# A change to a kernel

A Trainium2 kernel in raw Bass. Each change is traced through the code before it is run; then its result is given, and at the end why.

## The inputs

The reference program's inputs, by name, type and shape:

~~~text
x: float32 [100000, 32]
src: int32 [25000]
dst: int32 [25000]
edge_attr_10: float32 [25000, 10]
edge_attr_3: float32 [25000, 3]
edge_weight: float32 [25000]
L0_gnn_W1: float32 [10, 16]
L0_gnn_W2: float32 [16, 896]
L1_gnn_Wq: float32 [4, 32, 32]
L1_gnn_Wk: float32 [4, 32, 32]
L1_gnn_Wv: float32 [4, 32, 32]
L1_gnn_Wout: float32 [32, 32]
~~~

## The kernel

This version passes the check below. Parts that the changes do not touch are left out, as marked.

~~~python
import numpy as np
import concourse.bass as bass
from concourse import mybir
# ... lines 4 to 9 stand in the diff
P = 128
FEAT = 32
EMB = 10
HID = 16
MOUT = 8
HEADS = 4
EPS = 1e-5
TANH_GAIN = 1.593
PW_S = 0.17677669529663687
PW_V = 0.25
BIG = float(1 << 20)
FAR = 1.0e30
def build_gnn(nc, x, src, dst, attr10, attr3, weight, W1, W2, Wq, Wk, Wv, Wout, out):
    N = x.shape[0]
    E = src.shape[0]
    T = -(-E // P)
    T = -(-T // 28) * 28
    TAIL = E - (P - 1) * T
    assert 0 < TAIL <= T and T % 28 == 0
    GA = 7
    NGA = T // GA
    ITA = NGA // 2
    GB = 4
# ... lines 33 to 41 stand in the diff
    DREM = N - P * RPP
    assert 0 < DLAST < DR and DREM <= P and NGA % 2 == 0
    agg = nc.dram_tensor("agg_rows", [N, FEAT], F32, kind="Internal").ap()
    ctx = ExitStack()
    with ctx:
        def sb(name, shape, dt=F32):
            return ctx.enter_context(nc.sbuf_tensor(name, shape, dt))
        def pb(name, cols=512):
            return ctx.enter_context(nc.psum_tensor(name, [P, cols], F32))
        def sem(name):
            return ctx.enter_context(nc.semaphore(name))
        idx = sb("idx", [P, 2, T + 28], I32)
# ... lines 54 to 58 left out
        dstf = sb("dstf", [P, T])
        same = sb("same", [P, T + 1])
# ... lines 61 to 64 left out
        msg = sb("msg", [P, T, FEAT])
        run = sb("run", [P, T + 1, FEAT])
        back = sb("back", [P, T, FEAT])
        x1d = xsd[:, :, 1, :]
        h1d = msg
# ... lines 70 to 81 stand in the diff
        taken_a = {0: 0, 1: 0}
        def in_a(layer, *dims):
            n, at = int(np.prod(dims)), taken_a[layer]
            taken_a[layer] += n
            assert taken_a[layer] <= 4 * HEADS * T
            v = area_a[:, at:at + n]
            names = "abc"[:len(dims)]
            return v.rearrange(f"p ({' '.join(names)}) -> p {' '.join(names)}", **dict(zip(names, dims))) \
                if len(dims) > 1 else v
        emb = in_a(0, T, EMB)
        unit = in_a(0, T, 3)
        wn = in_a(0, T)
        score = in_a(1, HEADS, T)
# ... lines 95 to 101 stand in the diff
            n, at = int(np.prod(dims)), taken_b[layer]
            taken_b[layer] += n
            assert taken_b[layer] <= AREA, taken_b
            v = area_b[0:parts, at:at + n]
            names = "abcd"[:len(dims)]
            return v.rearrange(f"p ({' '.join(names)}) -> p {' '.join(names)}", **dict(zip(names, dims))) \
                if len(dims) > 1 else v
        raw = in_b(0, 2, GA, 2, FEAT)
# ... lines 110 to 124 stand in the diff
        q1s = in_b(1, NSB, GB, FEAT)
        h1s = in_b(1, NSB, GB, FEAT)
        hprod = in_b(1, GB, HEADS, FEAT)
        h1d_blk = in_b(1, P)
        h1dT = in_b(1, P)
        ytmp = in_b(1, GB, FEAT)
        yfirst = in_b(1, GB, FEAT)
        first_far = in_b(1, T)
        last_far = in_b(1, T)
# ... lines 134 to 137 left out
        idx_ring = sb("idx_ring", [P, 2, 2, GA], I32)
# ... lines 139 to 141 left out
        row_ring = sb("row_ring", [P, 2, GA, FEAT])
        NST = 2 * GA + DR
        stat = sb("stat", [P, 4, NST])
# ... lines 145 to 153 left out
        ends = sb("ends", [P, 2, FEAT])
        endT = sb("endT", [FEAT, 2, P])
# ... lines 156 to 163 stand in the diff
        wtop = T * FEAT
        wqk = msg_flat[:, wtop - 96:wtop].rearrange("p (a f) -> p a f", a=3)
# ... lines 166 to 169 left out
        turnA = pb("turnA")
        turnB = pb("turnB")
        tens = [pb("tens0", 1024), pb("tens1", 1024)]
        spare = pb("spare")
        s_pad = sem("pads_set")
        s_edges = sem("edges_loaded")
# ... lines 176 to 182 stand in the diff
        s_gsb = sem("folded_weights_on_sbuf")
        s_gbd = sem("block_weights_loaded")
        s_flags = sem("partition_flags_ready")
        s_id0 = sem("identity_zeroed")
# ... lines 187 to 193 stand in the diff
        s_cross = sem("crossing_flags_ready")
        s_crossT = sem("crossing_flags_turned")
        s_istg = sem("indices_staged")
# ... lines 197 to 199 left out
        s_rawa = sem("raw_read_by_scalar")
        s_cen = sem("centred")
# ... lines 202 to 208 stand in the diff
        s_hps = sem("hidden_product_ready")
        s_hid = sem("hidden_ready")
        s_turn = sem("channels_turned")
        s_turned = sem("turned_channels_on_sbuf")
        s_tens = sem("tensor_product_ready")
        s_tfree = sem("tensor_product_read")
        s_outs = sem("outputs_summed")
        s_tanh = sem("gates_ready")
        s_run = sem("running_sums_ready")
# ... lines 218 to 261 left out
        s_hold = {e: sem(f"held_{e}") for e in ("act", "dve", "pe", "pool", "sp")}
        def hold(eng, name, *waits):
            for s, v in waits:
                eng.wait_ge(s, v)
            eng.sem_inc(s_hold[name], 1)
        def full(ap, dims):
            return ap.to_broadcast(dims)
# ... lines 269 to 276 left out
            eng.dma_start(dest[P - 1:P, 0:TAIL * w], v).then_inc(s, 16)
            return 48
# ... lines 279 to 285 stand in the diff
            edge_loads(sp, dst_i[:, :], dst, s_edges)
            edge_loads(sp, idx[:, 0, :], src, s_edges)
            border = dst[0:(P - 1) * T].rearrange("(p n) -> p n", n=T)[:, T - 1:T]
            sp.dma_start(edge_i[1:P, 0:1], border, allow_slow_non_contiguous=True).then_inc(s_edges, 16)
            border = dst[T:(P - 1) * T].rearrange("(p n) -> p n", n=T)[:, 0:1]
            sp.dma_start(edge_i[0:P - 2, 1:2], border, allow_slow_non_contiguous=True).then_inc(s_edges, 16)
            sp.dma_start(edge_i[P - 2:P - 1, 1:2],
                         dst[(P - 1) * T:(P - 1) * T + 1].rearrange("(p n) -> p n", n=1)).then_inc(s_edges, 16)
            edge_loads(sp, unit[:, :, :].rearrange("p t c -> p (t c)"), attr3, s_feat)
            edge_loads(sp, wn, weight, s_feat)
            edge_loads(sp, emb[:, :, :].rearrange("p t c -> p (t c)"), attr10, s_feat)
# ... lines 297 to 301 left out
                return ap[:, bass.ds(g * (DR * FEAT), n * FEAT)]
            def slot(b, n):
# ... lines 304 to 309 stand in the diff
            sp.dma_start(agg[ZC * P * ZR:ZC * P * ZR + P * ZREST, :].rearrange("(p a) f -> p (a f)", p=P),
                         zeros[:, 0:ZREST * FEAT]).then_inc(s_zfill, 16)
            sp.dma_start(agg[N - ZREM:N, :], zeros[0:ZREM, 0:FEAT]).then_inc(s_zfill, 16)
            def store(g, b, n):
                hold(sp, "sp", (s_ddone, g + 1))
                sp.dma_start(chunk(orows, g, n), slot(b, n)).then_inc(s_dst, 16)
            with sp.Fori(0, ITA - 2) as i:
                for b in range(2):
                    g = i * 2 + b
                    store(g, b, DR)
                    hold(sp, "sp", (s_dst, (g + 1) * 16))
                    sp.dma_start(slot(b, DR), chunk(xrows, g + 2, DR)).then_inc(s_xl[b], 16)
            store(NGA - 4, 0, DR)
            sp.wait_ge(s_dst, (NGA - 3) * 16)
            sp.dma_start(slot(0, DR), chunk(xrows, NGA - 2, DR)).then_inc(s_xl[0], 16)
            store(NGA - 3, 1, DR)
            sp.wait_ge(s_dst, (NGA - 2) * 16)
            sp.dma_start(slot(1, DLAST), chunk(xrows, NGA - 1, DLAST)).then_inc(s_xl[1], 16)
            sp.dma_start(xin[0:DREM, 1, DLAST, :], x[P * RPP:N, :]).then_inc(s_xl[1], 16)
            store(NGA - 2, 0, DR)
            store(NGA - 1, 1, DLAST)
            sp.dma_start(out[P * RPP:N, :], xin[0:DREM, 1, DLAST, :]).then_inc(s_dst, 16)
            sp.wait_ge(s_dst, (NGA + 1) * 16)
        @block.gpsimd
        def _(pool):
            nc.gpsimd.memset(ident[:], 0.0).then_inc(s_id0, 1)
# ... lines 336 to 341 stand in the diff
                    for side in range(2):
                        nc.gpsimd.indirect_dma_start(
                            raw[:, b, t, side, :], None, x,
                            bass.IndirectOffsetOnAxis(ap=idx_ring[:, b, side, t:t + 1], axis=0)
                        ).then_inc(s_gath[b], 16)
            def scatters(g, b):
                hold(pool, "pool", (s_rows, g + 1))
                for t in range(GA):
                    nc.gpsimd.indirect_dma_start(
                        agg, bass.IndirectOffsetOnAxis(ap=sidx_ring[:, b, t:t + 1], axis=0),
                        row_ring[:, b, t, :], None, bounds_check=N - 1, oob_is_err=False
                    ).then_inc(s_scat, 16)
            def scattered(g):
                pool.wait_ge(s_scat, (g + 1) * (16 * GA))
                pool.sem_inc(s_rfree, 1)
            pool.sem_inc(s_rfree, 2)
# ... lines 358 to 383 left out
            pool.wait_ge(s_dst, (NGA + 1) * 16)
            pool.sem_inc(s_ofree, NSB)
            def out_scatters(i, first):
                for s in range(NSB):
                    k = i * NSB + s
                    if not first:
                        pool.wait_ge(s_osc[s], i * (16 * GB))
                        pool.sem_inc(s_ofree, 1)
                    hold(pool, "pool", (s_orow, k + 1), (s_sstg, k + 1))
                    for t in range(GB):
                        nc.gpsimd.indirect_dma_start(
                            out, bass.IndirectOffsetOnAxis(ap=sidx_ring_b[:, s, t:t + 1], axis=0),
                            out_ring[:, s, t, :], None, bounds_check=N - 1, oob_is_err=False
# ... lines 397 to 401 left out
            nc.gpsimd.indirect_dma_start(out, bass.IndirectOffsetOnAxis(ap=fixidx[:, 0:1], axis=0),
                                         fixrow[:], None, bounds_check=N - 1, oob_is_err=False
                                         ).then_inc(s_last, 16)
            for s in range(NSB):
                pool.wait_ge(s_osc[s], ITB * 16 * GB)
# ... lines 407 to 432 stand in the diff
            assert len(loads) == N_LOADS
            def stage_indices(g, b):
# ... lines 435 to 444 stand in the diff
            nc.scalar.copy(wqkvT, turnA[0:FEAT, 0:3 * P].rearrange("p (a e) -> p a e", a=3)).then_inc(s_wTs, 1)
            act.wait_ge(s_gps, 1)
            nc.scalar.activation(gu[:, 0, :], turnB[0:FEAT, 0:P], ACT.Copy, scale=float(FEAT) ** -0.5)
            nc.scalar.activation(gu[:, 1, :], turnB[0:FEAT, P:2 * P], ACT.Copy,
                                 scale=1.0 / HEADS).then_inc(s_gsb, 1)
# ... lines 450 to 453 left out
            def cols(ap, start, n, axis_len=None):
                return ap[:, start:start + n] if isinstance(start, int) else ap[:, bass.ds(start, n)]
# ... lines 456 to 461 stand in the diff
            def squares(n, gathered, dense):
                act.wait_ge(s_cen, n)
                if gathered:
                    nc.scalar.activation(pos, cen.rearrange("p (t s) f -> p t s f", s=2), ACT.Relu)
                    last = nc.scalar.activation(sqr, cen, ACT.Square)
                if dense:
                    last = nc.scalar.activation(dsqr[:], dcen[:], ACT.Square)
                last.then_inc(s_sq, 1)
            def deviation(n):
                act.wait_ge(s_var, n)
                nc.scalar.activation(stat[:, 2, :], stat[:, 1, :], ACT.Sqrt, bias=eps[:, 0:1],
                                     scale=1.0 / FEAT).then_inc(s_std, 1)
            def hidden(g, b):
                act.wait_ge(s_embT, g + 1)
                nc.scalar.copy(embT, small[0:GA * EMB, 0:P]).then_inc(s_embS, 1)
# ... lines 477 to 497 stand in the diff
                if not last:
                    take_rows(g + 1, 1 - b, i + 1 + b)
# ... lines 500 to 505 stand in the diff
            with act.Fori(0, ITA - 1) as i:
                for b in range(2):
# ... lines 508 to 511 left out
            nc.scalar.activation(back[:], msg[:], ACT.Square).then_inc(s_dq, 1)
            act.wait_ge(s_dv, 1)
            nc.scalar.activation(seg_f[:, 2, :], seg_f[:, 1, :], ACT.Sqrt, bias=eps[:, 0:1],
                                 scale=1.0 / FEAT).then_inc(s_dd, 1)
            def stage_src(k, s):
                return nc.scalar.copy(idx_ring_b[:, s, :],
                                      idx[:, 0, k * GB:(k + 1) * GB] if isinstance(k, int)
                                      else idx[:, 0, bass.ds(k * GB, GB)]).then_inc(s_istgb, 1)
            for s in range(NSB):
                stage_src(s, s)
            def sources(i, s, turn):
                k = i * NSB + s
                hold(act, "act", (s_gb[s], turn * (16 * GB)))
# ... lines 525 to 527 left out
            def stage_dst(k):
                return nc.scalar.copy(h1d_blk.rearrange("p (t f) -> p t f", f=FEAT),
                                      cols(h1d, k * GB, GB)).then_inc(s_hdB, 1)
# ... lines 531 to 533 left out
            def layer1(i, s, last):
                k = i * NSB + s
                act.wait_ge(s_hdT, k + 1)
                nc.scalar.copy(h1dT, turnA[:, 0:P]).then_inc(s_hdS, 1)
# ... lines 538 to 544 left out
                nc.scalar.activation(stat_b[:, s, 2, :], stat_b[:, s, 1, :], ACT.Sqrt, bias=eps[:, 0:1],
                                     scale=1.0 / FEAT).then_inc(s_bd, 1)
                hold(act, "act", (s_hsT, k + 1))
                nc.scalar.copy(h1sT[:, k, :] if isinstance(k, int) else h1sT[:, bass.ds(k, 1), :],
                               turnB[:, 0:P] if isinstance(k, int) else turnB[:, None, 0:P]).then_inc(s_hsS, 1)
# ... lines 550 to 556 left out
            with act.Fori(0, ITB) as i:
                for s in range(NSB):
                    k = i * NSB + s
                    hold(act, "act", (s_vused, k + 1))
                    nc.scalar.copy(h1sT_ring[:, s:s + 1].rearrange("p s t f -> p s (t f)"),
                                   h1sT[:, bass.ds(k, 1), :]).then_inc(s_hvB, 1)
                    hold(act, "act", (s_ofree, k + 1))
# ... lines 564 to 570 stand in the diff
            mm.then_inc(s_wT, 1)
            pe.wait_ge(s_wTs, 1)
            for h in range(HEADS):
                w = slice(h * FEAT, (h + 1) * FEAT)
                nc.tensor.matmul(turnB[0:FEAT, w], wqkvT[:, 0, w], wqkvT[:, 1, w], start=True, stop=True)
                mm = nc.tensor.matmul(turnB[0:FEAT, P + h * FEAT:P + (h + 1) * FEAT], wqkvT[:, 2, w], wout,
                                      start=True, stop=True)
            mm.then_inc(s_gps, 1)
            pe.wait_ge(s_cross, 1)
            for a in range(3):
                mm = nc.tensor.transpose(small[0:FEAT, a * P:(a + 1) * P], crossing[:, a, :], ident[:])
            mm.then_inc(s_crossT, 1)
# ... lines 583 to 589 stand in the diff
                pe.wait_ge(s_embB, g + 1)
                nc.tensor.transpose(small[0:GA * EMB, 0:P], emb_blk[:, b], ident[:]).then_inc(s_embT, 1)
                pe.wait_ge(s_embS, g + 1)
# ... lines 593 to 615 stand in the diff
                for b in range(2):
                    products(i * 2 + b, b)
                    prepare(i * 2 + b + 1, 1 - b)
            products(NGA - 2, 0)
            prepare(NGA - 1, 1)
            products(NGA - 1, 1)
            def cross(n, done):
                pe.wait_ge(s_ends, done + 1)
                nc.tensor.transpose(small[0:n, 0:P], ends[:, 0, 0:n], ident[:])
                nc.tensor.transpose(small[0:n, P:2 * P], ends[:, 1, 0:n], ident[:]).then_inc(s_endT, 1)
                pe.wait_ge(s_carT, done + 1)
                nc.tensor.transpose(small[:, 2 * P:2 * P + n], carryT[0:n, 0, :], ident[0:n, 0:n])
                nc.tensor.transpose(small[:, 2 * P + FEAT:2 * P + FEAT + n], carryT[0:n, 1, :],
                                    ident[0:n, 0:n]).then_inc(s_car, 1)
# ... lines 630 to 633 left out
            with pe.Fori(0, ITB) as i:
                for s in range(NSB):
# ... lines 636 to 638 left out
                    nc.tensor.transpose(turnA[:, 0:P], h1d_blk, ident[:]).then_inc(s_hdT, 1)
# ... lines 640 to 643 left out
                    nc.tensor.transpose(turnB[:, 0:P], h1s[:, s].rearrange("p t f -> p (t f)"),
                                        ident[:]).then_inc(s_hsT, 1)
# ... lines 646 to 657 left out
        def _(dve):
            v = nc.vector
            def cols(ap, start, n):
                return ap[:, start:start + n] if isinstance(start, int) else ap[:, bass.ds(start, n)]
            def spread(ap, axis, dims):
                full = [slice(None)] * (len(ap.shape) + 1)
                full[axis] = None
                return ap[tuple(full)].to_broadcast(dims)
            q = slice(96, P)
            v.memset(idx[:], 0)
            v.memset(edge_i[:], -1)
            v.memset(dst_i[q, TAIL:T], int(BIG))
            v.memset(unit[q, TAIL:T, :], 1.0)
            v.memset(wn[q, TAIL:T], 0.0)
# ... lines 672 to 679 stand in the diff
            v.memset(eps[:], EPS)
            v.memset(same[:], 0.0)
# ... lines 682 to 695 stand in the diff
            v.tensor_tensor(crossing[:, 0, 0:1], edge_f[:, 0:1], dstf[:, 0:1], ALU.is_equal)
            v.tensor_tensor(crossing[:, 1, 0:1], dstf[:, T - 1:T], edge_f[:, 1:2], ALU.is_equal)
            v.drain()
            v.tensor_copy(crossing[:, 2, :], first_run[:, T - 1:T].to_broadcast([P, FEAT]))
            v.tensor_copy(crossing[:, 0, 1:FEAT], crossing[:, 0, 0:1].to_broadcast([P, FEAT - 1]))
            v.tensor_copy(crossing[:, 1, 1:FEAT], crossing[:, 1, 0:1].to_broadcast([P, FEAT - 1])).then_inc(s_cross, 1)
            goes_on = same_far
            v.tensor_copy(goes_on[:, 0:T - 1], same[:, 1:T])
# ... lines 704 to 709 left out
            v.scalar_tensor_tensor(sidx[:], goes_on[:, 0:T], BIG, dstf[:], ALU.mult, ALU.add)
            v.scalar_tensor_tensor(fixidx[:], fixrow[:, 0:1], BIG, dstf[:, 0:1], ALU.mult, ALU.add)
            dve.wait_ge(s_feat, 16 * 9)
            v3 = msg_flat[:, 0:3 * T].rearrange("p (t c) -> p t c", c=3)
            v.tensor_tensor(v3, unit, unit, ALU.mult)
            v.tensor_scalar(wn, wn, TANH_GAIN, None, ALU.mult)
            v.drain()
            v.tensor_reduce(dstf[:], v3, AX, ALU.add).then_inc(s_vsq, 1)
# ... lines 718 to 728 left out
            v.reciprocal(dstf[:], same_far[:, 0:T])
# ... lines 730 to 742 stand in the diff
            def centre(b_next, turn, g, b, dense_wait):
                if b_next is not None:
                    hold(dve, "dve", (s_gath[b_next], turn * (16 * 2 * GA)))
                    rows = raw[:, b_next].rearrange("p t s f -> p (t s) f")
                    v.tensor_reduce(stat[:, 0, 0:NG2], rows, AX, ALU.add)
                if g is not None:
                    hold(dve, "dve", (s_xl[b], dense_wait))
                    v.tensor_reduce(stat[:, 0, NG2:NST], xin[:, b], AX, ALU.add)
                v.drain()
                v.tensor_scalar(stat[:, 3, :], stat[:, 0, :], 1.0 / FEAT, None, ALU.mult)
                v.drain()
                if b_next is not None:
                    last = v.tensor_tensor(cen, rows, spread(stat[:, 3, 0:NG2], 2, [P, NG2, FEAT]), ALU.subtract)
                    last.then_inc(s_rawd, 1)
                if g is not None:
                    last = v.tensor_tensor(dcen[:], xin[:, b], spread(stat[:, 3, NG2:NST], 2, [P, DR, FEAT]),
                                           ALU.subtract)
                v.drain().then_inc(s_cen, 1)
            def variance(n, gathered, dense):
                dve.wait_ge(s_sq, n)
                if gathered:
                    last = v.tensor_reduce(stat[:, 1, 0:NG2], sqr, AX, ALU.add)
                if dense:
# ... lines 766 to 793 stand in the diff
                v.drain()
                v.tensor_tensor(vmix, vmix, outs[:, :, 3 * MOUT:].rearrange("p t (k w) -> p t w k", k=3), ALU.add)
# ... lines 796 to 811 stand in the diff
                v.drain()
            def layer0(i, b, last):
                g = i * 2 + b
                wait = (i + 1) * 16
                if last:
# ... lines 817 to 846 stand in the diff
            def cross(n, done, far):
# ... lines 848 to 874 left out
            v.tensor_tensor(fixrow[:], back[:, 0, :], carry[:, 0, :], ALU.add).then_inc(s_fix, 1)
# ... lines 876 to 893 left out
            v.tensor_tensor(msg[:], x1d, spread(s3, 2, [P, T, FEAT]), ALU.subtract).then_inc(s_dc, 1)
            dve.wait_ge(s_dq, 1)
            v.tensor_reduce(s1, back[:], AX, ALU.add).then_inc(s_dv, 1)
# ... lines 897 to 903 left out
            dve.sem_inc(s_agread, NSB)
            dve.sem_inc(s_qfree, 1)
            def source_rows(i, s, turn):
# ... lines 907 to 916 left out
                v.tensor_tensor(c1s[:, s], x1s[:, s], spread(stat_b[:, s, 3, :], 2, [P, GB, FEAT]),
                                ALU.subtract).then_inc(s_bc, 1)
            source_rows(0, 0, 1)
            def scores(i, s, last):
# ... lines 921 to 927 left out
                v.tensor_reduce(stat_b[:, s, 1, :], q1s[:, s], AX, ALU.add).then_inc(s_bv, 1)
# ... lines 929 to 935 left out
                v.tensor_tensor(hprod, tens[s % 2][:, 0:GB * P].rearrange("p (t h f) -> p t h f", t=GB, h=HEADS),
                                spread(h1s[:, s], 2, [P, GB, HEADS, FEAT]), ALU.mult).then_inc(s_qfree, 1)
# ... lines 938 to 964 left out
            v.tensor_tensor(seg_b, score, seg_m, ALU.subtract).then_inc(s_sm, 1)
# ... lines 966 to 989 left out
            dve.sem_inc(s_vfree, 1)
            dve.sem_inc(s_vused, NSB)
            with dve.Fori(0, ITB) as i:
                for s in range(NSB):
                    k = i * NSB + s
                    hold(dve, "dve", (s_v, k + 1))
                    v.tensor_tensor(hprod, tens[s % 2][:, 0:GB * P].rearrange("p (t h f) -> p t h f", t=GB, h=HEADS),
                                    score[:, :, bass.ds(k * GB, GB)].rearrange("p h t -> p t h")[:, :, :, None]
                                    .to_broadcast([P, GB, HEADS, FEAT]), ALU.mult).then_inc(s_vfree, 1)
# ... lines 999 to 1036 left out
~~~

## The check

Each version is built for the chip and then run in the instruction-level simulator with its race detector on. The run must end, and the outputs must be finite and agree with the reference within bounds. A version can fail by a data race, a semaphore race, a deadlock, NaN or inf, wrong values, a read of memory that it has not written, or a refusal by the build. The simulator fills memory that was never written with NaN and refuses most reads of bytes that still belong to an earlier tile.

## Change 1, to the kernel above

~~~diff
--- before.py
+++ after.py
@@ -4,6 +4,7 @@
 from contextlib import ExitStack
 F32 = mybir.dt.float32
 I32 = mybir.dt.int32
+BF16 = mybir.dt.bfloat16
 ALU = mybir.AluOpType
 ACT = mybir.ActivationFunctionType
 AX = mybir.AxisListType.X
@@ -33,9 +34,10 @@
     NSB = 7
     NGB = T // GB
     ITB = NGB // NSB
-    CH = 2 * FEAT + 2 * MOUT
-    OUTS = 6 * MOUT
-    HALF = HID // 2 * OUTS
+    SC = 4 * MOUT
+    VU = 2 * MOUT
+    OG = 3 * MOUT
+    OUTS = 2 * OG
     RPP = N // P
     DR = -(-RPP // NGA)
     DLAST = RPP - (NGA - 1) * DR
@@ -70,12 +72,14 @@
         base = run
         h1sT = back[:, :, :].rearrange("p t f -> p (t f)").rearrange("p (k e) -> p k e", e=P)
         prod = back[:, :, :].rearrange("p t f -> p (t f)")[:, 0:GA * HID * OUTS].rearrange(
-            "p (t j o) -> p t j o", t=GA, o=OUTS)
+            "p (b j o) -> p b j o", b=2 * GA, o=OG)
         ident = sb("ident", [P, P])
         eps = sb("eps", [P, 1])
         wscale = sb("wscale", [P, 1])
         w1bd = sb("w1bd", [GA * EMB, GA * HID])
-        w2r = sb("w2r", [CH, HID, OUTS])
+        w_s = sb("w2_scalar_stack", [4 * SC, 2, HID, OG], BF16)
+        w_v = sb("w2_vector_stack", [6 * VU, HID, MOUT], BF16)
+        identb = sb("identb", [P, P], BF16)
         gbd = sb("gbd", [P, GB, P])
         ubd = sb("ubd", [P, GB, P])
         area_a = sb("features_or_scores", [P, 4 * HEADS * T])
@@ -95,7 +99,7 @@
         seg_f = in_a(1, HEADS, T)
         seg_b = in_a(1, HEADS, T)
         seg_m = in_a(1, HEADS, T)
-        AREA = 5920
+        AREA = 7832
         area_b = sb("working_buffers", [P, AREA])
         taken_b = {0: 0, 1: 0}
         def in_b(layer, *dims, parts=P):
@@ -110,15 +114,26 @@
         cen = in_b(0, GA * 2, FEAT)
         sqr = in_b(0, GA * 2, FEAT)
         pos = in_b(0, GA, 2, FEAT)
-        chan = in_b(0, GA, CH)
-        vprod = in_b(0, GA, 2 * MOUT, 3)
+        val_s = in_b(0, GA, SC)
+        val_v = in_b(0, GA, 3, VU)
+        stack_s = in_b(0, GA * 4 * SC // 2).bitcast(BF16).rearrange("p (t a c) -> p t a c", t=GA, a=4)
+        stack_v = in_b(0, GA * 3 * 6 * VU // 2).bitcast(BF16).rearrange("p (t a c) -> p t a c", t=GA * 3, a=6)
+        rest_s = sqr.rearrange("p n f -> p (n f)")[:, 0:GA * SC].rearrange("p (t c) -> p t c", c=SC)
+        rest_v = cen.rearrange("p n f -> p (n f)")[:, 0:GA * 3 * VU].rearrange("p (t c) -> p t c", c=VU)
+        vprod = pos.rearrange("p t s f -> p (t s f)")[:, 0:GA * 3 * VU].rearrange(
+            "p (t u k) -> p t u k", t=GA, k=3)
         emb_blk = in_b(0, 2, GA * EMB)
         embT = in_b(0, P, parts=GA * EMB)
         hid = in_b(0, 2, GA, HID)
-        chanT = in_b(0, GA, P, parts=CH)
-        outs = in_b(0, GA, OUTS)
-        gate = in_b(0, 2, GA, 2 * MOUT)
-        vmix = in_b(0, GA, MOUT, 3)
+        stackT_s = in_b(0, GA * P // 2).bitcast(BF16).rearrange("c (t e) -> c t e", t=GA)
+        stackT_v = in_b(0, GA * 3 * P // 2, parts=6 * VU).bitcast(BF16).rearrange("c (t k e) -> c t k e", t=GA, k=3)
+        msgT = in_b(0, FEAT, GA + 1)
+        runT = in_b(0, 2, FEAT, GA + 1)
+        sameT = in_b(0, 2, FEAT, GA + 1)
+        behind = back[:, :, :].rearrange("p t f -> p (t f)")[:, GA * HID * OUTS:]
+        outs = behind[:, 0:GA * OUTS].rearrange("p (t o) -> p t o", t=GA)
+        gate = behind[:, 336:336 + 4 * GA * MOUT].rearrange("p (a t o) -> p a t o", a=2, t=GA)
+        vmix = behind[:, 560:560 + 3 * GA * MOUT].rearrange("p (t w k) -> p t w k", t=GA, w=MOUT)
         agg_ring = in_b(1, NSB, GB, FEAT)
         x1s = in_b(1, NSB, GB, FEAT)
         c1s = in_b(1, NSB, GB, FEAT)
@@ -156,8 +171,19 @@
         carryT = sb("carryT", [FEAT, 2, P])
         carry = sb("carry", [P, 2, FEAT])
         back_flat = back[:, :, :].rearrange("p t f -> p (t f)")
-        w2a = back_flat[0:CH, 0:HID * OUTS].rearrange("p (j o) -> p j o", o=OUTS)
-        w2b = back_flat[0:CH, HID * OUTS:HID * OUTS * 3 // 2].rearrange("p (j o) -> p j o", o=OUTS // 2)
+        def in_back(at, parts, *dims):
+            n = int(np.prod(dims))
+            names = "abc"[:len(dims)]
+            return back_flat[0:parts, at:at + n].rearrange(f"p ({' '.join(names)}) -> p {' '.join(names)}",
+                                                           **dict(zip(names, dims)))
+        w2s = in_back(0, SC, HID, OG)
+        w2d = in_back(384, VU, HID, MOUT)
+        w2e = in_back(512, VU, HID, MOUT)
+        w2v = in_back(640, VU, HID, MOUT)
+        w2s_rest = in_back(768, SC, HID, OG)
+        w2v_rest = in_back(1152, VU, HID, MOUT)
+        w2s_part = back_flat[0:SC, 1280:1280 + 576].bitcast(BF16).rearrange("p (a j o) -> p a j o", a=3, o=OG)
+        w2v_part = back_flat[0:VU, 1856:1856 + 192].bitcast(BF16).rearrange("p (a j o) -> p a j o", a=3, o=MOUT)
         msg_flat = msg[:, :, :].rearrange("p t f -> p (t f)")
         ZR = 28
         zeros = xsd[:, T - ZR // 2:T, :, :].rearrange("p t s f -> p (t s f)")
@@ -176,7 +202,8 @@
         s_feat = sem("edge_features_loaded")
         s_wz = sem("weight_buffers_zeroed")
         s_wl = sem("weights_loaded")
-        s_w2 = sem("w2_built")
+        s_w2p = sem("w2_parts_ready")
+        s_w2 = sem("w2_stacks_loaded")
         s_wT = sem("attention_weights_turned")
         s_wTs = sem("turned_weights_on_sbuf")
         s_gps = sem("folded_weights_ready")
@@ -187,7 +214,6 @@
         s_id = sem("identity_ready")
         s_zset = sem("zeros_set")
         s_zfill = sem("agg_rows_zeroed")
-        s_idx = sem("indices_ready")
         s_const = sem("act_constants_ready")
         s_vsq = sem("vector_norms_summed")
         s_vstd = sem("vector_norms_ready")
@@ -202,7 +228,13 @@
         s_sq = sem("squared")
         s_var = sem("variance_summed")
         s_std = sem("deviation_ready")
-        s_chan = sem("channels_ready")
+        s_val = sem("channels_ready")
+        s_part1 = sem("first_parts_ready")
+        s_rest1 = sem("first_rests_ready")
+        s_part2 = sem("second_parts_ready")
+        s_chan = sem("stacks_ready")
+        s_same = sem("segment_flags_spread")
+        s_mfree = sem("messages_kept")
         s_embB = sem("emb_block_staged")
         s_embT = sem("emb_turned")
         s_embS = sem("emb_on_sbuf")
@@ -279,7 +311,7 @@
         ZC = N // (P * ZR)
         ZREST = (N - ZC * P * ZR) // P
         ZREM = N - ZC * P * ZR - P * ZREST
-        N_LOADS = GA + 2 * (3 + 2 * 3) + 3 + 3 + 1
+        N_LOADS = 2 * 3 + 2 + GA + 3 + 1
         @block.sync
         def _(sp):
             sp.wait_ge(s_pad, 1)
@@ -304,6 +336,12 @@
                 return xin[:, b, 0:n, :].rearrange("p r f -> p (r f)")
             for b in range(2):
                 sp.dma_start(slot(b, DR), chunk(xrows, b, DR)).then_inc(s_xl[b], 16)
+            sp.wait_ge(s_w2p, 1)
+            for turn, parts in enumerate(((0, 0, 0, 1), (2, 1, 1))):
+                for place, part in enumerate(parts):
+                    sp.dma_start(w_s[place * SC:(place + 1) * SC, turn, :, :], w2s_part[:, part]).then_inc(s_w2, 16)
+            for place, part in enumerate((0, 0, 1, 1, 2, 0)):
+                sp.dma_start(w_v[place * VU:(place + 1) * VU, :, :], w2v_part[:, part]).then_inc(s_w2, 16)
             sp.wait_ge(s_zset, 1)
             sp.dma_start(agg[0:ZC * P * ZR, :].rearrange("(c p a) f -> p c (a f)", c=ZC, p=P),
                          zeros[:, None, :].to_broadcast([P, ZC, ZR * FEAT])).then_inc(s_zfill, 16)
@@ -336,6 +374,8 @@
             pool.wait_ge(s_id0, 1)
             nc.gpsimd.affine_select(out=ident[:], in_=ident[:], compare_op=ALU.not_equal, fill=1.0, base=0,
                                     pattern=[[-1, P]], channel_multiplier=1).then_inc(s_id, 1)
+            pool.wait_ge(s_id, 1)
+            nc.gpsimd.tensor_copy(identb[:], ident[:]).then_inc(s_id, 1)
             def gathers(g, b):
                 hold(pool, "pool", (s_istg, g + 1), (s_rawd, g + 1), (s_rawa, g + 1))
                 for t in range(GA):
@@ -407,26 +447,22 @@
             pool.wait_ge(s_last, 16)
         @block.scalar
         def _(act):
+            act.sem_inc(s_rawa, 2)
+            act.sem_inc(s_mfree, 1)
             act.wait_ge(s_wz, 1)
             loads = []
             def load(dest, source):
                 act.dma_start(dest, source).then_inc(s_wl, 16)
                 loads.append(1)
+            w2_rows = W2.rearrange("j (i u w) -> i u j w", i=7, w=MOUT)
+            WA_S, WB_S, WA_G, WB_G, WC, WD, WE = range(7)
+            load(w2d, w2_rows[WD])
+            load(w2e, w2_rows[WE])
+            for rows, plan in ((slice(0, VU), (WA_S, WA_G, WC)), (slice(VU, SC), (WB_S, WB_G, WE))):
+                for col, which in enumerate(plan):
+                    load(w2s[rows, :, col * MOUT:(col + 1) * MOUT], w2_rows[which])
             for t in range(GA):
                 load(w1bd[t * EMB:(t + 1) * EMB, t * HID:(t + 1) * HID], W1)
-            w2v = W2.rearrange("j (i u w) -> i u j w", i=7, w=MOUT)
-            WA_S, WB_S, WA_G, WB_G, WC, WD, WE = range(7)
-            for side in range(2):
-                u = slice(side * MOUT, (side + 1) * MOUT)
-                at = side * FEAT
-                for col, which in ((0, WA_S), (1, WA_G), (2, WC)):
-                    load(w2a[at:at + MOUT, :, col * MOUT:(col + 1) * MOUT], w2v[which, u])
-                for k in range(3):
-                    rows = slice(at + MOUT + k, at + FEAT, 3)
-                    load(w2a[rows, :, (3 + k) * MOUT:(4 + k) * MOUT], w2v[WD, u])
-                    load(w2b[rows, :, k * MOUT:(k + 1) * MOUT], w2v[WE, u])
-            for col, which in ((0, WB_S), (1, WB_G), (2, WE)):
-                load(w2a[2 * FEAT:CH, :, col * MOUT:(col + 1) * MOUT], w2v[which])
             for a, w in enumerate((Wq, Wk, Wv)):
                 load(wqk[:, a, :], w.rearrange("h f o -> (h f) o"))
             load(wout, Wout)
@@ -435,10 +471,6 @@
                 return nc.scalar.copy(idx_ring[:, b, :, :],
                                       idx[:, :, g * GA:(g + 1) * GA] if isinstance(g, int)
                                       else idx[:, :, bass.ds(g * GA, GA)]).then_inc(s_istg, 1)
-            act.wait_ge(s_idx, 1)
-            stage_indices(0, 0)
-            stage_indices(1, 1)
-            act.sem_inc(s_rawa, 2)
             act.wait_ge(s_vsq, 1)
             nc.scalar.activation(same_far[:, 0:T], dstf[:, :], ACT.Sqrt).then_inc(s_vstd, 1)
             act.wait_ge(s_wT, 1)
@@ -456,6 +488,8 @@
             def take_rows(g, b, turn):
                 nc.scalar.copy(emb_blk[:, b].rearrange("p (t c) -> p t c", c=EMB),
                                cols(emb, g * GA, GA)).then_inc(s_embB, 1)
+                nc.scalar.copy(sameT[:, b, :, 1:], cols(same, g * GA, GA)[:, None, :].to_broadcast(
+                    [P, FEAT, GA])).then_inc(s_same, 1)
                 hold(act, "act", (s_gath[b], turn * (16 * 2 * GA)))
                 nc.scalar.copy(cols(xsd, g * GA, GA), raw[:, b]).then_inc(s_rawa, 1)
                 stage_indices(g + 2, b)
@@ -477,21 +511,36 @@
                 act.wait_ge(s_hps, g + 1)
                 nc.scalar.activation(hid[:, b].rearrange("p t j -> p (t j)"), small[:, P:P + GA * HID], ACT.Relu,
                                      scale=2.0 ** 0.5 / (4 * EMB ** 0.5)).then_inc(s_hid, 1)
-                act.wait_ge(s_turn, g * 2 + 1)
-                nc.scalar.copy(chanT[:, 0:4, :].rearrange("c t e -> c (t e)"), turnA[0:CH, :]).then_inc(s_turned, 1)
-                act.wait_ge(s_turn, g * 2 + 2)
-                nc.scalar.copy(chanT[:, 4:GA, :].rearrange("c t e -> c (t e)"),
-                               turnB[0:CH, 0:(GA - 4) * P]).then_inc(s_turned, 1)
+                for pair in range(4):
+                    n = 2 if pair < 3 else 1
+                    bank = (turnA, turnB)[pair % 2][:, :].bitcast(BF16).rearrange("c (t a e) -> c t a e", t=2, a=4)
+                    act.wait_ge(s_turn, g * 4 + pair + 1)
+                    nc.scalar.copy(stackT_s[:, 2 * pair:2 * pair + n, :], bank[:, 0:n, 0, :])
+                    nc.scalar.copy(stackT_v[:, 2 * pair:2 * pair + n], bank[0:6 * VU, 0:n, 1:4, :]).then_inc(s_turned, 1)
+            def split(n):
+                act.wait_ge(s_val, n)
+                nc.scalar.copy(stack_s[:, :, 0:4:3, :], val_s[:, :, None, :].to_broadcast([P, GA, 2, SC]))
+                nc.scalar.copy(stack_v[:, :, 0:6:2, :],
+                               val_v.rearrange("p t k u -> p (t k) u")[:, :, None, :].to_broadcast(
+                                   [P, GA * 3, 3, VU])).then_inc(s_part1, 1)
+                act.wait_ge(s_rest1, n)
+                nc.scalar.copy(stack_s[:, :, 1, :], rest_s)
+                nc.scalar.copy(stack_v[:, :, 1:4:2, :],
+                               rest_v[:, :, None, :].to_broadcast([P, GA * 3, 2, VU])).then_inc(s_part2, 1)
             def gates(g):
                 act.wait_ge(s_outs, g + 1)
                 nc.scalar.activation(gate[:, 0], outs[:, :, 0:2 * MOUT], ACT.Tanh).then_inc(s_tanh, 1)
             def stage_rows(g, b):
                 hold(act, "act", (s_run, g + 1), (s_rfree, g + 1))
-                nc.scalar.copy(row_ring[:, b], cols(run, g * GA + 1, GA))
+                sums = runT[:, b, :, 1:].rearrange("p f t -> p t f")
+                nc.scalar.copy(cols(msg, g * GA, GA), msgT[:, :, 1:].rearrange("p f t -> p t f"))
+                nc.scalar.copy(cols(run, g * GA + 1, GA), sums).then_inc(s_mfree, 1)
+                nc.scalar.copy(row_ring[:, b], sums)
                 nc.scalar.copy(sidx_ring[:, b], cols(sidx, g * GA, GA)).then_inc(s_rows, 1)
             take_rows(0, 0, 1)
             squares(1, True, False)
             deviation(1)
+            split(1)
             hidden(0, 0)
             def layer0(i, b, last):
                 g = i * 2 + b
@@ -500,6 +549,7 @@
                 squares(g + 2, not last, True)
                 deviation(g + 2)
                 if not last:
+                    split(g + 2)
                     hidden(g + 1, 1 - b)
                 gates(g)
                 stage_rows(g, b)
@@ -564,7 +614,7 @@
                     nc.scalar.copy(sidx_ring_b[:, s, :], sidx[:, bass.ds(k * GB, GB)]).then_inc(s_sstg, 1)
         @block.tensor
         def _(pe):
-            pe.wait_ge(s_id, 1)
+            pe.wait_ge(s_id, 2)
             pe.wait_ge(s_wl, 16 * N_LOADS)
             for a in range(3):
                 mm = nc.tensor.transpose(turnA[0:FEAT, a * P:(a + 1) * P], wqk[:, a, :], ident[:])
@@ -583,7 +633,7 @@
             pe.wait_ge(s_flags, 1)
             pe.wait_ge(s_gsb, 1)
             pe.wait_ge(s_feat, 16 * 9)
-            pe.wait_ge(s_w2, 1)
+            pe.wait_ge(s_w2, 16 * 13)
             def prepare(g, b):
                 if not (isinstance(g, int) and g == 0):
                     pe.wait_ge(s_hid, g)
@@ -593,23 +643,31 @@
                 nc.tensor.matmul(small[:, P:P + GA * HID], embT, w1bd[:], start=True, stop=True).then_inc(s_hps, 1)
                 pe.wait_ge(s_chan, g + 1)
                 for t in range(GA):
-                    bank = turnA if t < 4 else turnB
-                    mm = nc.tensor.transpose(bank[0:CH, (t % 4) * P:(t % 4 + 1) * P], chan[:, t, :], ident[:])
-                    if t in (3, GA - 1):
+                    pair = t // 2
+                    bank = (turnA, turnB)[pair % 2][:, :].bitcast(BF16).rearrange("c (t a e) -> c t a e", t=2, a=4)
+                    if t in (4, 6):
+                        pe.wait_ge(s_turned, g * 4 + pair - 1)
+                    nc.tensor.transpose(bank[:, t % 2, 0, :], stack_s[:, t].rearrange("p a c -> p (a c)"), identb[:])
+                    for k in range(3):
+                        mm = nc.tensor.transpose(bank[0:6 * VU, t % 2, 1 + k, :],
+                                                 stack_v[:, 3 * t + k].rearrange("p a c -> p (a c)"), identb[:])
+                    if t % 2 or t == GA - 1:
                         mm.then_inc(s_turn, 1)
             def products(g, b):
                 for t in range(GA):
                     n = g * GA + t
-                    if t == 0:
-                        pe.wait_ge(s_turned, g * 2 + 1)
-                    if t == 4:
-                        pe.wait_ge(s_turned, g * 2 + 2)
+                    if t % 2 == 0:
+                        pe.wait_ge(s_turned, g * 4 + (t // 2 + 1))
                     pe.wait_ge(s_tfree, n + 1)
                     bank = tens[(b + t) % 2]
-                    for half in range(2):
-                        mm = nc.tensor.matmul(bank[:, half * 512:half * 512 + HALF], chanT[:, t, :],
-                                              w2r[:, half * (HID // 2):(half + 1) * (HID // 2), :].rearrange(
-                                                  "c j o -> c (j o)"), start=True, stop=True)
+                    for turn in range(2):
+                        nc.tensor.matmul(bank[:, 0:HID * OG], stackT_s[:, t, :],
+                                         w_s[:, turn].rearrange("c j o -> c (j o)"), start=(turn == 0),
+                                         stop=(turn == 1))
+                    vec = bank[:, 512:512 + HID * OG].rearrange("p (j o) -> p j o", o=OG)
+                    for k in range(3):
+                        mm = nc.tensor.matmul(vec[:, :, k * MOUT:(k + 1) * MOUT], stackT_v[:, t, k, :], w_v[:],
+                                              start=True, stop=True)
                     mm.then_inc(s_tens, 1)
             prepare(0, 0)
             with pe.Fori(0, ITA - 1) as i:
@@ -672,8 +730,7 @@
             v.memset(emb[q, TAIL:T, :], 0.0).then_inc(s_pad, 1)
             v.memset(zeros, 0.0).then_inc(s_zset, 1)
             v.memset(w1bd[:], 0.0)
-            v.memset(w2a, 0.0)
-            v.memset(w2b, 0.0)
+            v.memset(w_s[3 * SC:4 * SC, 1], 0.0)
             v.memset(gbd[:], 0.0)
             v.memset(ubd[:], 0.0).then_inc(s_wz, 1)
             v.memset(run[:, 0, :], 0.0)
@@ -682,14 +739,20 @@
             v.memset(stat[:], 1.0)
             v.memset(keepT[:], 0.0)
             v.memset(endT[:], 0.0)
-            v.memset(wscale[:], PW_V)
-            v.drain()
-            v.memset(wscale[2 * FEAT:CH], 1.5 ** 0.5 * PW_V)
+            v.memset(runT, 0.0)
+            v.memset(sameT, 0.0)
+            v.memset(wscale[0:SC], 1.5 ** 0.5 * PW_V)
+            v.drain()
+            v.memset(wscale[0:VU], PW_V)
             dve.wait_ge(s_edges, 16 * 9)
             v.tensor_copy(dstf[:], dst_i[:])
             v.tensor_copy(edge_f[:], edge_i[:])
             v.drain()
-            v.tensor_scalar(idx[:, 1, 0:T], dstf[:], float(N - 1), None, ALU.min).then_inc(s_idx, 1)
+            v.tensor_scalar(idx[:, 1, 0:T], dstf[:], float(N - 1), None, ALU.min)
+            v.drain()
+            for b in range(2):
+                v.tensor_copy(idx_ring[:, b], idx[:, :, b * GA:(b + 1) * GA])
+            v.drain().then_inc(s_istg, 2)
             v.tensor_tensor(same[:, 1:T], dstf[:, 1:T], dstf[:, 0:T - 1], ALU.is_equal)
             v.tensor_scalar(first_run[:], dstf[:], dstf[:, 0:1], None, ALU.is_equal)
             v.tensor_scalar(last_run[:], dstf[:], dstf[:, T - 1:T], None, ALU.is_equal)
@@ -730,13 +793,21 @@
             v.drain()
             v.tensor_tensor(unit, unit, spread(dstf[:], 2, [P, T, 3]), ALU.mult)
             dve.wait_ge(s_wl, 16 * N_LOADS)
-            v.tensor_scalar(w2r[:, :, 0:2 * MOUT], w2a[:, :, 0:2 * MOUT], PW_S, None, ALU.mult)
-            v.tensor_scalar(w2r[:, :, 2 * MOUT:3 * MOUT], w2a[:, :, 2 * MOUT:3 * MOUT], wscale[0:CH, 0:1], None,
-                            ALU.mult)
-            v.tensor_scalar(w2a[:, :, 3 * MOUT:], w2a[:, :, 3 * MOUT:], PW_V * 3.0 ** -0.5, None, ALU.mult)
-            v.drain()
-            v.scalar_tensor_tensor(w2r[:, :, 3 * MOUT:], w2b, -PW_V * 6.0 ** -0.5, w2a[:, :, 3 * MOUT:],
-                                   ALU.mult, ALU.add).then_inc(s_w2, 1)
+            v.tensor_scalar(w2s[:, :, 0:2 * MOUT], w2s[:, :, 0:2 * MOUT], PW_S, None, ALU.mult)
+            v.tensor_scalar(w2s[:, :, 2 * MOUT:], w2s[:, :, 2 * MOUT:], wscale[0:SC, 0:1], None, ALU.mult)
+            v.tensor_scalar(w2d, w2d, PW_V * 3.0 ** -0.5, None, ALU.mult)
+            v.drain()
+            v.scalar_tensor_tensor(w2v, w2e, -PW_V * 6.0 ** -0.5, w2d, ALU.mult, ALU.add)
+            v.drain()
+            for part in range(3):
+                for whole, rest, parts in ((w2s, w2s_rest, w2s_part), (w2v, w2v_rest, w2v_part)):
+                    v.tensor_copy(parts[:, part], whole if part == 0 else rest)
+                v.drain()
+                for whole, rest, parts in ((w2s, w2s_rest, w2s_part), (w2v, w2v_rest, w2v_part)):
+                    if part < 2:
+                        v.tensor_tensor(rest, whole if part == 0 else rest, parts[:, part], ALU.subtract)
+                v.drain()
+            v.drain().then_inc(s_w2p, 1)
             dve.sem_inc(s_tfree, 2)
             dve.sem_inc(s_rawd, 2)
             NG2 = 2 * GA
@@ -766,28 +837,39 @@
                     last = v.tensor_reduce(stat[:, 1, NG2:NST], dsqr[:], AX, ALU.add)
                 v.drain().then_inc(s_var, 1)
             def channels(g):
-                v.tensor_tensor(chan[:, :, 0:2 * FEAT].rearrange("p t (s f) -> p t s f", s=2), pos,
-                                stat[:, 3, 0:NG2].rearrange("p (t s) -> p t s", s=2)[:, :, :, None].to_broadcast(
-                                    [P, GA, 2, FEAT]), ALU.mult)
-                v.drain()
+                scale = stat[:, 3, 0:NG2].rearrange("p (t s) -> p t s", s=2)
+                v.tensor_tensor(val_s[:, :, 0:VU].rearrange("p t (s u) -> p t s u", s=2), pos[:, :, :, 0:MOUT],
+                                spread(scale, 3, [P, GA, 2, MOUT]), ALU.mult)
                 for side in range(2):
-                    v.tensor_tensor(
-                        vprod[:, :, side * MOUT:(side + 1) * MOUT, :],
-                        chan[:, :, side * FEAT + MOUT:(side + 1) * FEAT].rearrange("p t (u k) -> p t u k", k=3),
-                        spread(cols(unit, g * GA, GA), 2, [P, GA, MOUT, 3]), ALU.mult)
-                v.drain()
-                v.tensor_reduce(chan[:, :, 2 * FEAT:CH], vprod, AX, ALU.add).then_inc(s_chan, 1)
+                    v.tensor_tensor(val_v[:, :, :, side * MOUT:(side + 1) * MOUT].rearrange("p t k u -> p t u k"),
+                                    pos[:, :, side, MOUT:].rearrange("p t (u k) -> p t u k", k=3),
+                                    scale[:, :, side:side + 1][:, :, :, None].to_broadcast([P, GA, MOUT, 3]), ALU.mult)
+                v.drain()
+                v.tensor_tensor(vprod, val_v.rearrange("p t k u -> p t u k"),
+                                spread(cols(unit, g * GA, GA), 2, [P, GA, VU, 3]), ALU.mult)
+                v.drain()
+                v.tensor_reduce(val_s[:, :, VU:], vprod, AX, ALU.add).then_inc(s_val, 1)
+            def first_rest(n):
+                dve.wait_ge(s_part1, n)
+                v.tensor_tensor(rest_s, val_s, stack_s[:, :, 0, :], ALU.subtract)
+                v.tensor_tensor(rest_v, val_v.rearrange("p t k u -> p (t k) u"), stack_v[:, :, 0, :],
+                                ALU.subtract).then_inc(s_rest1, 1)
+            def third_part(n):
+                dve.wait_ge(s_part2, n)
+                v.tensor_tensor(stack_s[:, :, 2, :], rest_s, stack_s[:, :, 1, :], ALU.subtract)
+                v.tensor_tensor(stack_v[:, :, 5, :], rest_v, stack_v[:, :, 1, :], ALU.subtract).then_inc(s_chan, 1)
             def multiply(g, b, t):
                 dve.wait_ge(s_tens, g * GA + (t + 1))
                 v.tensor_tensor(
-                    prod[:, t].rearrange("p (a j) o -> p a j o", a=2),
-                    tens[(b + t) % 2][:, :].rearrange("p (a c) -> p a c", a=2)[:, :, 0:HALF].rearrange(
-                        "p a (j o) -> p a j o", o=OUTS),
-                    hid[:, b, t, :].rearrange("p (a j) -> p a j", a=2)[:, :, :, None].to_broadcast(
-                        [P, 2, HID // 2, OUTS]), ALU.mult).then_inc(s_tfree, 1)
-            def messages(g):
-                v.drain()
-                v.tensor_reduce(outs, prod.rearrange("p t j o -> p t o j"), AX, ALU.add).then_inc(s_outs, 1)
+                    prod[:, 2 * t:2 * t + 2],
+                    tens[(b + t) % 2][:, :].rearrange("p (a c) -> p a c", a=2)[:, :, 0:HID * OG].rearrange(
+                        "p a (j o) -> p a j o", o=OG),
+                    hid[:, b, t, :][:, None, :, None].to_broadcast([P, 2, HID, OG]), ALU.mult).then_inc(s_tfree, 1)
+            def messages(g, b):
+                v.drain()
+                v.tensor_reduce(outs.rearrange("p t (a o) -> p (t a) o", a=2), prod.rearrange("p b j o -> p b o j"),
+                                AX, ALU.add).then_inc(s_outs, 1)
+                v.tensor_copy(msgT[:, :, 0:1], runT[:, 1 - b, :, GA:])
                 v.drain()
                 v.tensor_tensor(vmix, spread(outs[:, :, 2 * MOUT:3 * MOUT], 3, [P, GA, MOUT, 3]),
                                 spread(cols(unit, g * GA, GA), 2, [P, GA, MOUT, 3]), ALU.mult)
@@ -796,16 +878,14 @@
                 hold(dve, "dve", (s_tanh, g + 1))
                 v.tensor_tensor(gate[:, 1], gate[:, 0], spread(cols(wn, g * GA, GA), 2, [P, GA, 2 * MOUT]), ALU.mult)
                 v.drain()
-                m = cols(msg, g * GA, GA)
-                v.tensor_copy(m[:, :, 0:MOUT], gate[:, 1, :, 0:MOUT])
-                v.tensor_tensor(m[:, :, MOUT:].rearrange("p t (w k) -> p t w k", k=3), vmix,
+                hold(dve, "dve", (s_mfree, g + 1), (s_same, g + 1))
+                v.tensor_copy(msgT[:, 0:MOUT, 1:].rearrange("p f t -> p t f"), gate[:, 1, :, 0:MOUT])
+                v.tensor_tensor(msgT[:, MOUT:, 1:].rearrange("p (w k) t -> p t w k", k=3), vmix,
                                 spread(gate[:, 1, :, MOUT:], 3, [P, GA, MOUT, 3]), ALU.mult)
-                for t in range(GA):
-                    n = g * GA + t
-                    v.drain()
-                    last = v.scalar_tensor_tensor(cols(run, n + 1, 1), cols(run, n, 1), cols(same, n, 1),
-                                                  cols(msg, n, 1), ALU.mult, ALU.add)
-                last.then_inc(s_run, 1)
+                v.drain()
+                v.tensor_tensor_scan(runT[:, b].rearrange("p f t -> p (f t)"),
+                                     sameT[:, b].rearrange("p f t -> p (f t)"),
+                                     msgT.rearrange("p f t -> p (f t)"), 0.0, ALU.mult, ALU.add).then_inc(s_run, 1)
             def invert(n):
                 dve.wait_ge(s_std, n)
                 v.reciprocal(stat[:, 3, :], stat[:, 2, :])
@@ -817,30 +897,38 @@
                     wait = (i + 2) * 16
                 centre(None if last else 1 - b, i + 1 + b, g, b, wait)
                 dve.wait_ge(s_hid, g + 1)
-                for t in range(0, 4):
+                for t in range(0, 3):
                     multiply(g, b, t)
                 variance(g + 2, not last, True)
-                for t in range(4, 6):
+                for t in range(3, 5):
                     multiply(g, b, t)
                 invert(g + 2)
                 if not last:
                     channels(g + 1)
+                multiply(g, b, 5)
                 v.scalar_tensor_tensor(dcen[:], dcen[:], 0.0, spread(stat[:, 3, NG2:NST], 2, [P, DR, FEAT]),
                                        ALU.max, ALU.mult)
+                if not last:
+                    first_rest(g + 2)
                 multiply(g, b, 6)
                 v.drain()
                 v.tensor_tensor(xin[:, b], xin[:, b], dcen[:], ALU.add).then_inc(s_ddone, 1)
-                messages(g)
+                if not last:
+                    third_part(g + 2)
+                messages(g, b)
             centre(0, 1, None, None, None)
             dve.wait_ge(s_gbd, 16 * 2 * GB)
             variance(1, True, False)
             invert(1)
             channels(0)
+            first_rest(1)
+            third_part(1)
             with dve.Fori(0, ITA - 1) as i:
                 for b in range(2):
                     layer0(i, b, False)
             layer0(ITA - 1, 0, False)
             layer0(ITA - 1, 1, True)
+            dve.wait_ge(s_mfree, NGA + 1)
             v.drain()
             for f in range(FEAT):
                 v.tensor_tensor_scan(back[:, ::-1, f], same[:, T:0:-1], msg[:, ::-1, f], 0.0, ALU.mult, ALU.add)
~~~

### Trace

1. The hunks, in order.
   - BF16 is added. CH and HALF give way to SC=32, VU=16, OG=24, OUTS=48.
   - `prod` is reshaped to [P,14,16,24]. w2r becomes bf16 `w_s` and `w_v`; `identb` is added.
   - AREA goes from 5920 to 7832. New in `area_b`: val_*, stack_*, stackT_*, msgT, runT, sameT. rest_s sits in sqr, rest_v in cen, vprod in pos. outs, gate and vmix move to `back` past 5376.
   - W2 staging in `back` is relaid.
   - Semaphores: s_idx goes; s_w2p, s_val, s_part1, s_rest1, s_part2, s_same and s_mfree come.
   - SP gains 13 DMAs; Pool writes identb; ACT gains `split` and writes msg and run; PE uses bf16 views of turnA/turnB; DVE stages the first indices, splits the weights and uses a scan.

2. Is there space? Layer 0 of `area_b`: raw 896, cen, sqr and pos 448 each (2240), val_s 224, val_v 336 (2800), stack_s 448, stack_v 1008 (4256), emb_blk 140, embT 128, hid 224 (4748), stackT_s 448, stackT_v 1344 (6540), msgT 256, runT 512, sameT 512: 7820 ≤ 7832. In `back`, 5376+560+168=6104 words need T≥191. T follows from E of 25000: 196. The visible layer 1 sizes, 5504+2T against the old 5920, allow T=196, and then `back` holds 6272. Growth is 7648+1536+256+256−3072, about 6.6 KB per partition; the whole total cannot be formed.

3. Weight loads. `load` runs 2+6+7+3+1=19 times, and N_LOADS=6+2+7+3+1=19. w2s gets rows 0:16 and 16:32 in three 8-wide columns, so all 24 columns are written and no memset is missed. w2d and w2e are loaded whole. wscale is set to 1.5**0.5*PW_V on 0:32, drained, then PW_V on 0:16. WC lies on rows 0:16 and WE on 16:32, so the scales match the former ones.

4. Splitting the weights. Each copy to a part is followed by a drain before the subtraction that reads it, and each subtraction by a drain. `v.drain().then_inc(s_w2p, 1)` precedes SP's reads. Placements 4+3+6=13 match `pe.wait_ge(s_w2, 16 * 13)`. Block 3 of turn 1 of w_s has no DMA, but `v.memset(w_s[3 * SC:4 * SC, 1], 0.0)` fills it. Could `prod` overwrite parts in `back` still being copied? `multiply` waits s_tens, which follows PE's s_w2 wait, so it cannot.

5. Algebra. Scalar stack is x1,x2,x3,x1; weights are w1,w1,w1,w2, then w3,w2,w2,0. Vector stack is x1,x2,x1,x2,x1,x3 against w1,w1,w2,w2,w3,w1. Every leading product occurs once; what is dropped is below the third bf16 part. Place 3 in turn 1 multiplies finite x1 by zero.

6. Indices. DVE writes idx_ring for both slots, drains, and adds 2 to s_istg. ACT adds to the same semaphore: can it meet Pool's wait for 1 or 2? ACT's first `stage_indices(2, 0)` follows its hold on s_gath[0], which needs gathers(0), which held s_istg ≥ 1. Since the 2 comes in one increment, both early waits are already met. The removed s_idx wait is covered for ACT's read of idx by that same chain.

7. Channels. `channels` reads all of pos before a drain, and only then is vprod written over pos. rest_s replaces sqr after `variance` read it; rest_v replaces cen after ACT's squares, known through s_sq. ACT's next `squares` waits s_cen, and DVE's next `centre` comes after s_part2 plus drains. At start-up, does `third_part(1)` read rest_s too early on the same engine? It waits s_part2, which ACT raises only after s_rest1. That increment is on the second subtraction; the DVE queue is strict FIFO, and the next DVE instruction does not start before the pipe empties, so the first subtraction is done as well.

8. PSUM turns. A bank viewed as bf16 is 2×4×128=1024 elements, 2 KiB. Outputs are bf16 from bf16, with unit step, even length and 256-byte starts. The Trainium skill's PSUM page says 1- or 2-byte transposes write two slots per word, so each element lands correctly here. For g=0, t=4 reuses turnA after s_turned ≥ 1 and t=6 reuses turnB after ≥ 2. For g+1, `products(g)` has already waited 4g+4. ACT overwrites stackT only after an s_turn that follows the matmuls of g; matmuls complete in program order.

9. Products. Bank 0 accumulates start then stop over 384 columns. In bank 1 three matmuls with start=True write disjoint columns. Does a later start destroy an earlier k? The PSUM page says it clears bits and keeps data, and none of these accumulates. The DVE view of [P,2,16,24] reads only columns 0:384 and 512:896, all written. s_tfree starts at 2 and alternation by (b+t)%2 holds over seven tiles.

10. Deadlock, trip g. DVE: centre, multiplies 0–2, variance, 3–4, invert, channels (s_val g+2), 5, first_rest, 6, third_part (s_chan g+2), messages. ACT: squares, deviation, split, hidden(g+1), gates(g). PE's product 6 needs tfree 7g+7, given after multiply 4; multiplies 5 and 6 need only s_tens and split, never hidden. PE's `prepare(g+1)` then has s_chan g+2. `messages` follows and gates can run. In the last trip the gathered parts are skipped on both ACT and DVE, so counts agree.

11. Running sums. g=0 copies runT[1], zeroed, into msgT column 0. sameT column 0 is zero, so each feature's scan restarts from the carry; column t+1 uses same[g*GA+t], as the old loop did. s_mfree is 1 at first, and stage_rows(g−1) makes it g+1, matching the hold. The column-0 copy precedes that hold, yet ACT reads only `msgT[:, :, 1:]`: disjoint bytes. sameT[1-b] is rewritten after stage_rows(g−1) held s_run. ACT's first sameT write follows s_vsq, after the memset and drains.

12. The row_ring copy reads runT after the s_mfree increment. runT[b] is next written at g+2, after s_mfree g+3, hence after that copy on ACT's FIFO. At the end DVE waits NGA+1. Does layer 1 overwrite runT under the last row_ring copy? runT starts at word 6796, beyond the old limit of 5920, so it stays clear.

13. identb: Pool waits s_id 1, copies, and PE waits 2. SP's added wait on s_w2p needs edge and feature loads, issued earlier on SP, the weight loads, which ACT issues, and s_crossT and s_vstd on the way; none of these waits for it.

14. No fault was found. The riskiest new access is ACT's read of runT beside DVE's next scan, closed by `hold(dve, "dve", (s_mfree, g + 1), (s_same, g + 1))` and the two runT slots. What remains open is the SBUF total and builder checks. The forecast is a pass.

Verdict before the run: it passes the check (chance of passing: 77 in 100).

### Result

The version passed the check.

## Why change 1 passed

A near version failed with a data race:

~~~text
RaceCondition: Single-core race (core 0)
WRITE(msg) without proper synchronization with prior op READ(msg) which is DVE instruction #1021, but this WRITE is only synchronized with DVE instructions through #1020.
Prior Instruction I-2946 : DVE TensorScalarPtr out=[dt.float32@back_set+6240:[[6272, 128], [-32, 196]]] in=[dt.float32@same_set+196:[[197, 128], [-1, 196]], 0, dt.float32@msg_set+6240:[[6272, 128], [-32, 196]]] op0=AluOpType.mult reverse0=False op1=AluOpType.add reverse1=False apply_transpose=False is_tensor_scalar_addr=False is_scalar_tensor_tensor=True is_tensor_tensor_scan=True negate_second_output=False 
[cut]
~~~

From that version to this one:

~~~diff
--- before.py
+++ after.py
@@ -929,4 +929,5 @@
             layer0(ITA - 1, 0, False)
             layer0(ITA - 1, 1, True)
+            dve.wait_ge(s_mfree, NGA + 1)
             v.drain()
             for f in range(FEAT):
~~~

The easiest place to break was the hand-over of `msg` after the last trip. Before the change DVE wrote `msg` itself, so the `v.drain()` before the backward scans was enough. Now ACT writes it: `stage_rows` copies `msgT` into `cols(msg, g * GA, GA)` and increments s_mfree on the next copy. The last trip's DVE hold, `(s_mfree, g + 1)`, asks for NGA, which covers only the trip before. `dve.wait_ge(s_mfree, NGA + 1)` asks for the last one: 1 at the start plus NGA calls of `stage_rows`. With the 196 edge columns in the message, NGA is 28 and the wait is for 29.

The near version differs by that line alone. Its message names the read: the first backward scan, DVE instruction #1021, reading `msg_set+6240` in steps of -32, which is column 195, feature 0. The WRITE(msg) is ordered with DVE only through #1020. The writer's instruction is not printed; likely it is ACT's last copy into `msg`.

The rule comes from the code and the message: `v.drain()` orders DVE's own work, not ACT's write, so here it is a semaphore counted to the last copy that orders the scan after it.

The trace in hindsight. The forecast was right. Step 12 names the deciding wait in "At the end DVE waits NGA+1", but never ties it to the `msg` read of the backward scans; step 14 picked runT instead.

Step 7, "the next DVE instruction does not start before the pipe empties", is false: the Trainium skill's VectorE page says an op that is not held starts earlier, and calls the gap no data-visibility fence. The simulator accepted that ordering; the chip was not run.

Step 10, "multiplies 5 and 6 need only s_tens and split, never hidden", is false: both read `hid` behind `dve.wait_ge(s_hid, g + 1)`, and multiply 5 stands before the s_part1 wait. Only hidden(g+1) is not needed.

The pass settles the SBUF total and builder checks. The message's T of 196 gives `back` 6272 words against 6104.

To carry over. When a buffer's writer moves from the reading engine to another engine, check every later reader, including the one after the loop, for a wait counted to the last write; a drain on the reader's engine no longer orders it.
